# A change to a kernel

A Trainium2 kernel in raw Bass. Each change is traced through the code before it is run; then its result is given, and at the end why.

## The kernel

This version passes the check below. Parts that the changes do not touch are left out, as marked.

~~~python
from contextlib import ExitStack
import numpy as np
import concourse.bass as bass
from concourse import mybir
F32 = mybir.dt.float32
F16 = mybir.dt.float16
BF16 = mybir.dt.bfloat16
U32 = mybir.dt.uint32
I32 = mybir.dt.int32
U8 = mybir.dt.uint8
ALU = mybir.AluOpType
ACTF = mybir.ActivationFunctionType
AX = mybir.AxisListType.X
NB, SQ, D = 32, 64, 512
T = NB * SQ
# ... lines 16 to 18 left out
NC = T // TC
BC = TC // SQ
INTER = 1376
NSLOT, BOT, RDIM, VB = 128, 64, 48, 32
LN_EPS = 1e-5
ISQ = float(1.0 / np.sqrt(np.float32(DH)))
BIG = 1e30
# ... lines 26 to 28 left out
UNITS = [
# ... lines 30 to 33 left out
NU = len(UNITS[0])
# ... lines 35 to 39 left out
    def of(self, key=None, n=1):
        self.count += n
        self.value[key] = self.count
        return self.handle
# ... lines 44 to 51 left out
        self.do, self.real, self.passed = do, real, {}
    def wait_ge(self, signal, key):
        self.wait_count(signal, signal.value[key] if self.real else 0)
# ... lines 55 to 59 left out
def build(nc, din, out):
    ctx = ExitStack()
    with ctx:
# ... lines 63 to 65 left out
        def signal(name):
            s = Signal(ctx.enter_context(nc.semaphore("s_" + name)))
            every.append(s)
            return s
        X = sb("X", [128, T // 128, D], F32)
# ... lines 71 to 76 left out
        CST = sb("CST", [128, 260], F32)
# ... lines 78 to 81 left out
        PB = [ctx.enter_context(nc.psum_tensor(f"PB{i}", [128, 512], F32)) for i in range(8)]
# ... lines 83 to 86 left out
        IDN = CST[:, 0:128]
# ... lines 88 to 90 left out
        def sm(n):
            a = at[0]
            at[0] += n
            assert at[0] <= 960
            return SML[:, a:a + n]
        def words(a, n, dt=F32):
            v = AR[:, a:a + n]
            return v if dt == F32 else v.bitcast(dt)
# ... lines 99 to 144 left out
        def tw(rows, n):
            o = wpos[0]
            wpos[0] += n
            assert wpos[0] <= 4096
            return STG[0:rows, o:o + n]
        WQM = tw(128, 256).rearrange("p (k n) -> p k n", k=4)
        WU1 = tw(128, 512).rearrange("p (k n) -> p k n", k=4)
        AVT = tw(128, 512).rearrange("p (k n) -> p k n", k=4)
        WVD = tw(128, 128).rearrange("p (k n) -> p k n", k=4)
        WRT, AKT = tw(64, 48), tw(64, 128)
        WVU, AV3 = tw(32, 512), tw(128, 512)
# ... lines 156 to 162 stand in the diff
                self.ht = x.rearrange("p (k t) -> p k t", k=4)
                self.qy, self.ug = k[:, 0:512], k[:, 512:1024]
# ... lines 165 to 168 left out
        PLACE = [Place(c) for c in range(NC)]
        LNS, LNM, LNV, LNR, LNC, LNN, LNK = sm(24), sm(8), sm(4), sm(4), sm(4), sm(4), sm(4)
        MXT, SMT, RCT, RSQ, HLF = sm(16), sm(16), sm(16), sm(16), sm(16)
# ... lines 172 to 177 stand in the diff
        SCALED = [("c", c) for c in range(NC)] + [("w", L, g, k) for L in range(2) for g in range(NKV) for k in range(3)] + \
            [("sc", 0), ("sc", 1), ("l1",)]
        PRP = {key: sm(6) for key in SCALED}
# ... lines 181 to 192 left out
        landed = [signal(f"landed{i}") for i in range(8)]
        k_mm, v_mm, q_mm, s_mm, pt_mm, pv_mm, wo_mm, kt_mm, qn_mm, ln_mm = \
            [signal(n) for n in ("k_mm", "v_mm", "q_mm", "s_mm", "pt_mm", "pv_mm", "wo_mm", "kt_mm", "qn_mm", "ln_mm")]
        z_mm, gu_mm, y_mm, t_mm, row_mm, all_mm = [signal(n) for n in ("z_mm", "gu_mm", "y_mm", "t_mm", "row_mm", "all_mm")]
# ... lines 197 to 204 stand in the diff
        at_lo, x_add, ln_eps, ln_x, xt_lo, uq, hf, tab, k_e, k_ms, kt_lo, q_ms, l1_ok, t_dve, fin = \
            [signal(n) for n in ("at_lo", "x_add", "ln_eps", "ln_x", "xt_lo", "uq", "hf", "tab", "k_e", "k_ms", "kt_lo", "q_ms",
                                 "l1_ok", "t_dve", "fin")]
# ... lines 208 to 215 stand in the diff
        def w(L, g, kind):
            return ("w", L, g, kind)
# ... lines 218 to 305 left out
        for c, u in ((0, 27), (1, 29)):
            for v, slot, stage in (
# ... lines 308 to 314 stand in the diff
        plan(1, 30, 9, "t_stats", 2)
        TB_TURN = {0: (2, 3, 1, 6), 1: (2, 3, 1, 6), 2: (6, 7, 6, 7), 3: (6, 7, 6, 7)}
        TB_Q, TB_UP = (1, 1, 1), (2, 2, 6)
# ... lines 318 to 328 stand in the diff
        def plan_f(s, c, slot, *stage):
            SIDE.setdefault(("f", s, c, slot), []).append(stage)
# ... lines 331 to 381 left out
        before = {x: LN_TILES[n - 2] for n, x in enumerate(LN_TILES) if n > 1}
# ... lines 383 to 398 left out
        def sync(sp):
            xv = din["x"].rearrange("(t p) d -> p t d", p=128)
            ov = out.rearrange("(t p) d -> p t d", p=128)
            sp.do.dma_start(CST[:, :], din["const_f"]).then_inc(cst_in.of("cst", 16), 16)
            sp.do.dma_start(SHC[:, :], din["const_u"]).then_inc(sh_in.of("sh", 16), 16)
            held = {}
            for key, areas in LOADS:
                for a in areas:
                    for sig, k in spent(held[a]) if a in held else ():
                        sp.wait_ge(sig, k)
                    held[a] = key
                if key[0] == "x":
                    c = key[1]
                    sp.do.dma_start(X[:, 4 * c:4 * c + 4, :], xv[:, 4 * c:4 * c + 4, :]).then_inc(x_in[c].of(key, 16), 16)
# ... lines 413 to 417 left out
                elif key[0] == "w":
                    _, L, g, kind = key
                    i = areas[0]
                    if key == w(1, 0, 0):
                        sp.wait_ge(pv_mm, (0, NU - 1, 1))
# ... lines 423 to 440 left out
                elif key[0] == "tables":
                    name, n, wd = (("scales_gu", 4, 2752), ("scales_d", 10, 512))[key[1]]
                    sp.do.dma_start(STG[0:n, 0:wd], din[name]).then_inc(landed[0].of(key, 16), 16)
                    name, n, wd, o = (("qzeros_gu", 4, 344, 2752), ("qzeros_d", 10, 64, 512))[key[1]]
                    sp.do.dma_start(STG[0:n, o:o + wd].bitcast(U32), din[name]).then_inc(landed[0].of(key, 16), 16)
# ... lines 446 to 448 left out
                elif key[0] == "gu":
                    s, n = key[1], sum(step_tiles(key[1]))
                    q = AREA[0][:, 0:8 * n].rearrange("p (k f) -> p k f", k=4)
                    for k in range(KT):
                        for j in range(2):
                            sp.do.dma_start(q[:, k, j * n:(j + 1) * n].bitcast(U32),
                                            din["qw_gu"][16 * k:16 * k + 16, j * INTER + 256 * s:j * INTER + 256 * s + n]
                                            .unsqueeze(1).to_broadcast([16, 8, n])).then_inc(landed[0].of(key, 16), 16)
                elif key[0] == "dn":
                    s = key[1]
                    q = AREA[1][:, 0:1024].rearrange("p (j f) -> p j f", j=2)
                    for j, wd in enumerate(step_tiles(s)):
                        sp.do.dma_start(q[0:wd, j, :].bitcast(U32),
                                        din["qw_d"][32 * s + 16 * j:32 * s + 16 * j + wd // 8, :]
                                        .unsqueeze(1).to_broadcast([wd // 8, 8, D])).then_inc(landed[1].of(key, 16), 16)
                elif key[0] == "l1":
                    sp.wait_ge(lo_of(w(1, 0, 2)), (w(1, 0, 2), 3))
# ... lines 466 to 468 left out
                    for half in range(2):
                        sp.do.dma_start(MASK1[64 * half:64 * half + 64, :], din["mask1"]).then_inc(mask1_in.of("mask1", 16), 16)
                else:
                    for dst, src in (
# ... lines 473 to 478 left out
                        (LREL, din["log_rel"].to_broadcast([128, NSLOT])),
                        (BU2, din["bu2"].to_broadcast([128, 1])),
                        (GWT, din["gate_w1"].to_broadcast([128, 1])),
                        (GBT, din["gate_bias"].to_broadcast([128, 1])),
# ... lines 483 to 489 stand in the diff
            emptied = [()] * 8
            def bank(i, *after):
                for sig, key in emptied[i]:
                    pe.wait_ge(sig, key)
                emptied[i] = after
                return PB[i]
# ... lines 496 to 641 left out
            def scale(key, i):
# ... lines 643 to 698 left out
            def down(s, c, t01=(0, 1, 2, 3)):
                tiles, pl, hb = step_tiles(s), place(s), (4 * s + c) % 2
                for j in range(len(tiles)):
                    pe.wait_ge(uq_hi, ("d", s, j))
                    pe.wait_ge(uq_lo, ("d", s, j))
                    pe.wait_ge(h_hi, (s, c, j))
# ... lines 705 to 714 left out
            def tail_setup(part):
                if part == 0:
# ... lines 717 to 724 left out
                    pe.do.transpose(b[0:48, 0:64], WRT, IDN[0:64, 0:64]).then_inc(t_mm.of("wr"), 1)
# ... lines 726 to 771 left out
            def t_lg(c):
                b = bank(TB_LG[c], (t_dve, ("lg", c)))
                pe.wait_ge(t_act, ("u", c))
                for t in range(4):
                    m = pe.do.matmul(b[:, t:t + 1], PLACE[c].ug[:, t * 128:(t + 1) * 128], WU2[:, 0:1], start=True, stop=True)
                m.then_inc(t_mm.of(("lg", c)), 1)
# ... lines 778 to 784 stand in the diff
            def t_mean():
                b = bank(6, (t_dve, "mean"))
                pe.wait_ge(t_act, "log")
# ... lines 788 to 799 stand in the diff
                for k in range(KT):
                    m = pe.do.matmul(b[:, 0:128], WU1[:, k, :], PLACE[3].ht[:, k, tok], start=k == 0, stop=k == 3)
                m.then_inc(t_mm.of(("u", 3, t)), 1)
            def r_q(t):
                b, tok = bank(RB_Q[t], (t_act, ("q", 3, t))), slice(t * 128, (t + 1) * 128)
                pe.wait_ge(t_act, ("ht", 3, t))
                for k in range(KT):
                    m = pe.do.matmul(b[0:64, 0:128], WQM[:, k, :], PLACE[3].ht[:, k, tok], start=k == 0, stop=k == 3)
                m.then_inc(t_mm.of(("q", 3, t)), 1)
            def r_ra(t):
                b, tok = bank(RB_RA[t], (t_dve, ("a", 3, t))), slice(t * 128, (t + 1) * 128)
                pe.wait_ge(t_act, ("q", 3, t))
                pe.do.matmul(b[:, 0:128], PLACE[3].qy[0:64, tok], RKW, start=True, stop=True)
                pe.do.matmul(b[:, 128:256], PLACE[3].qy[0:64, tok], AKT, start=True, stop=True
                             ).then_inc(t_mm.of(("ra", 3, t)), 1)
            def r_lg():
                b = bank(TB_LG[3], (t_dve, ("lg", 3)))
                for t in range(4):
                    pe.wait_ge(t_act, ("u", 3, t))
                    m = pe.do.matmul(b[:, t:t + 1], PLACE[3].ug[:, t * 128:(t + 1) * 128], WU2[:, 0:1], start=True, stop=True)
# ... lines 820 to 826 stand in the diff
                     "t_q": t_q, "t_up": t_up, "t_ra": t_ra, "t_lg": t_lg, "t_turn_w": t_turn_w}
# ... lines 828 to 903 left out
            def last_tail():
                u = NU - 1
                t_out(1, 2)
# ... lines 907 to 919 stand in the diff
                r_ra(0)
                t_turn_tile(3, 3)
                r_up(2)
# ... lines 923 to 945 stand in the diff
            scale(("c", 0), 5)
            scale(w(0, 0, 1), 7)
# ... lines 948 to 992 left out
        def scalar(act):
            copy = ACTF.Copy
            def high(key):
# ... lines 996 to 1010 left out
                if (L, g) == (1, 0):
                    act.wait_ge(wo_mm, (0, NU - 1, 3))
# ... lines 1013 to 1145 left out
            def scale(key, i):
                if key[0] in ("c", "w"):
                    high(key)
            def table_scale(kind, part):
                n, wd, dst = ((4, 2752, SCT), (10, 512, SCD))[kind]
                if part == 3:
# ... lines 1152 to 1154 left out
                    act.do.activation(dst[0:n, :], STG[0:n, 0:wd], copy, scale=inverse(key)[0:n, :]).then_inc(tab_hi.of(kind), 1)
            def unpack_hi(s, k):
# ... lines 1157 to 1159 left out
                if s == 0:
                    act.wait_ge(q_mm, (0, NU - 1, 3))
                elif s == 1:
                    act.wait_ge(wo_mm, (0, NU - 1, 3))
                elif s == 2:
                    act.wait_ge(wo_mm, (0, NU - 1, 3))
                else:
                    act.wait_ge(gu_mm, (s - 2, NC - 1, 1, 1))
                act.do.activation(GUW[pl][0][:, k, 0:2 * n], q, copy).then_inc(uq_hi.of((s, k)), 1)
            def unpack_d(s, j):
# ... lines 1170 to 1172 left out
                if s == 0:
                    act.wait_ge(v_mm, (0, NU - 1, 0))
                elif s <= 2:
                    act.wait_ge(wo_mm, (0, NU - 1, 3))
                else:
                    act.wait_ge(y_mm, (s - 2, NC - 1, 3))
                act.do.activation(DW[pl][0][0:wd, j, :], q, copy).then_inc(uq_hi.of(("d", s, j)), 1)
            def gated(s, c, j):
# ... lines 1181 to 1184 left out
                if i == 0:
                    act.wait_ge(s_mm, (0, NU - 1, 1))
                for key in (("sc", 0), ("factors",)):
                    act.wait_ge(tab, key)
                act.do.activation(SG[j][0:wd, :], PB[2 * j][0:wd, :], ACTF.Silu, scale=power(("sc", 0))[0:wd, :]
                                  ).then_inc(silu_ok.of((s, c, j)), 1)
            def hidden(s, c, j):
# ... lines 1192 to 1195 left out
                elif i == 1:
                    act.wait_ge(pt_mm, (0, NU - 1, 1))
                else:
                    act.wait_ge(q_add, (NU - 1, 1))
                act.do.activation(HB[(4 * s + c) % 2][0][0:wd, j, :], SG[j][0:wd, :], copy).then_inc(h_hi.of((s, c, j)), 1)
            def tail_setup(part):
                if part == 0:
                    act.wait_ge(t_mm, "rk")
                    act.do.activation(RKT, PB[2][0:48, 0:128], copy).then_inc(t_act.of("rk"), 1)
                    act.wait_ge(t_mm, "t1")
                    act.do.activation(T1T, PB[3][0:32, 0:128], copy).then_inc(t_act.of("t1"), 1)
                    act.wait_ge(t_mm, "wr")
                    act.do.activation(WR48, PB[6][0:48, 0:64], copy).then_inc(t_act.of("wr"), 1)
                else:
                    act.wait_ge(t_mm, "av")
                    act.do.activation(AV3, PB[2][:, :], copy).then_inc(t_act.of("av"), 1)
                    act.wait_ge(t_mm, "rkw")
                    act.do.activation(RKW, PB[1][0:64, 0:128], copy).then_inc(t_act.of("rkw"), 1)
# ... lines 1214 to 1222 left out
            def t_q(c):
                act.wait_ge(t_mm, ("q", c))
                act.wait_ge(v_mm, (1, UNIT[1][NKV - 1, c], 1))
                act.do.activation(PLACE[c].qy[0:64, :], PB[TB_Q[c]][0:64, :], copy).then_inc(t_act.of(("q", c)), 1)
            def t_up(c):
# ... lines 1228 to 1235 stand in the diff
            def t_log():
                act.wait_ge(t_dve, ("var", NC - 1))
                act.do.activation(GATE, VAR[:, :], ACTF.Ln, bias=1.0, accum_out=TOT[:, 0:1]).then_inc(t_act.of("log"), 1)
            def t_learned():
                act.wait_ge(t_dve, ("lg", NC - 1))
                act.do.activation(VAR, LGT, ACTF.Exp, scale=-1.0).then_inc(t_act.of("learned"), 1)
            def t_gates():
                act.wait_ge(t_dve, "u")
                act.wait_ge(t_dve, "signs")
                act.do.activation(VAR, GATE, ACTF.Exp, scale=NGW, bias=NGB).then_inc(t_act.of("gate"), 1)
# ... lines 1246 to 1256 stand in the diff
                act.do.activation(PLACE[3].ug[:, tok], PB[RB_UP[t]][:, 0:128], ACTF.Gelu_apprx_tanh, bias=BU1
                                  ).then_inc(t_act.of(("u", 3, t)), 1)
            def r_q(t):
                tok = slice(t * 128, (t + 1) * 128)
                act.wait_ge(t_mm, ("q", 3, t))
# ... lines 1262 to 1269 stand in the diff
                act.wait_ge(t_mm, ("q", 3, t))
                act.do.activation(PLACE[3].w[:, tok], PB[RB_W[t]][:, 0:128], copy).then_inc(t_act.of(("w", 3, t)), 1)
            STAGE = {"scale": scale, "ln_norm": ln_norm, "ln_turn": ln_turn, "sc": table_scale, "unpack_hi": unpack_hi,
                     "unpack_d": unpack_d, "tail_setup": tail_setup, "t_turn": t_turn, "t_q": t_q, "t_up": t_up, "t_exp": t_exp,
# ... lines 1274 to 1352 left out
                weighed(1, u)
            def last_tail():
# ... lines 1355 to 1361 stand in the diff
                r_q(0)
# ... lines 1363 to 1393 stand in the diff
            ln_norm(0, 0, 0)
            values_0(0)
# ... lines 1396 to 1432 left out
        def vector(dve):
# ... lines 1434 to 1441 left out
            def peak(key, i):
                m = PRP[key][0:1, :]
                dve.wait_ge(row_mm, key)
                dve.do.tensor_reduce(m[:, 1:2], PB[i][0:1, 0:128], AX, ALU.max).then_inc(dv.of(), 1)
                small(m[:, 2:3], m[:, 1:2], 2.0 ** -100, 2.0 ** 100, ALU.max, ALU.min)
                small(m[:, 3:4].bitcast(U32), m[:, 2:3].bitcast(U32), 0x7F800000, None, ALU.bitwise_and, ALU.bypass, peak_ok, key)
            def to_scale(key, i, mul=1.0):
# ... lines 1449 to 1452 left out
                dve.do.reciprocal(m[:, 5:6], m[:, 4:5]).then_inc(scale_ok.of(key), 1)
            scaled = set()
            def scale(key, i):
# ... lines 1456 to 1564 left out
            def soft_max_0(u):
                v = [by_batch(SS[:, pair, :]) for pair in range(2)]
                mx = [MXT[:, pair * BC:(pair + 1) * BC] for pair in range(2)]
# ... lines 1568 to 1579 left out
            def soft_max_1(u):
                v = [by_batch(SS[:, pair, :]) for pair in range(2)]
                mx = [MXT[:, pair * BC:(pair + 1) * BC] for pair in range(2)]
# ... lines 1583 to 1633 left out
            def output(L, u, t):
# ... lines 1635 to 1638 left out
                xs = X[:, 4 * c + t, :]
# ... lines 1640 to 1718 left out
                dve.do.tensor_tensor(q, q.bitcast(U32), PB[iz][:, 0:2 * n], ALU.subtract).then_inc(uq.of((s, k, "sub")), 1)
# ... lines 1720 to 1734 left out
            def hidden(s, c, j):
                wd = step_tiles(s)[j]
                dve.wait_ge(silu_ok, (s, c, j))
# ... lines 1738 to 1740 left out
            def down(s, c, t01=(0, 1, 2, 3)):
                dve.wait_ge(tab, ("factors",))
                for t in t01:
                    xs = X[:, 4 * c + t, :]
# ... lines 1745 to 1749 left out
            def l1_setup(part):
# ... lines 1751 to 1753 left out
                if part == 0:
# ... lines 1755 to 1757 left out
                    dve.do.tensor_reduce(m[:, 0:1], wv, AX, ALU.max, apply_absolute_value=True).then_inc(amax.of(("l1",)), 1)
# ... lines 1759 to 1766 left out
            def t_stats_tile(c, t):
# ... lines 1768 to 1770 left out
                dve.do.bn_stats(LNS[:, 6 * t:6 * t + 6], X[:, 4 * c + t, :]).then_inc(dv.of(), 1)
# ... lines 1772 to 1774 left out
            def t_norm_tile(c, t):
                dve.wait_ge(ln_pow, (3, c, t) if c == NC - 1 else (3, c))
                dve.wait_ge(ln_mm, before[3, c, t])
                if (c, t) != (0, 0) and (c, t) != (0, 1):
                    dve.wait_ge(x_add2, before[3, c, t][1:])
                dve.do.tensor_scalar(LNB[:, t % 2, :], X[:, 4 * c + t, :], LNM[:, 2 * t:2 * t + 1], LNR[:, t:t + 1],
                                     ALU.subtract, ALU.mult).then_inc(ln_x.of((3, c, t)), 1)
# ... lines 1782 to 1791 left out
            def t_ra(c):
# ... lines 1793 to 1801 left out
                dve.do.scalar_tensor_tensor(p.a, PB[TB_A[c]][:, :].rearrange("p (t n) -> p t n", t=4), 0.125, lrel,
                                            ALU.mult, ALU.add).then_inc(t_dve.of(("a", c)), 1)
# ... lines 1804 to 1807 left out
            def t_top(c):
                p, m8 = PLACE[c], M8[:, 32 * (c % 2):32 * (c % 2) + 32]
                dve.wait_ge(t_dve, ("r", c))
                for t in range(4):
# ... lines 1812 to 1841 stand in the diff
            def t_mean():
                dve.wait_ge(t_mm, "mean")
                step(TOT[:, 1:2], PB[6][:, 0:1], 1.0 / T, 1e-6, ALU.mult, ALU.add, "mean")
                dve.wait_ge(t_dve, "mean")
                dve.do.reciprocal(TOT[:, 2:3], TOT[:, 1:2]).then_inc(t_dve.of(), 1)
                dve.wait_ge(t_act, "log")
# ... lines 1848 to 1853 left out
            def one_over(key):
                dve.wait_ge(t_act, key)
                dve.do.tensor_scalar(VAR, VAR, 1e30, 1.0, ALU.min, ALU.add).then_inc(t_dve.of(), 1)
                dve.wait_count(t_dve, t_dve.count)
                dve.do.reciprocal(VAR, VAR).then_inc(t_dve.of((key, "sigmoid")), 1)
                dve.wait_ge(t_dve, (key, "sigmoid"))
            def t_gates():
                one_over("learned")
                dve.wait_ge(t_dve, "gate0")
                dve.do.scalar_tensor_tensor(GATE, VAR, 2.5, GATE, ALU.mult, ALU.add).then_inc(t_dve.of(), 1)
                step(GATE, GATE, 0.0, 5.0, ALU.max, ALU.min)
                step(GATE, GATE, 0.5, 1.0 / 1.5, ALU.subtract, ALU.mult)
                step(GATE, GATE, 0.0, 1.0, ALU.max, ALU.min, "u")
# ... lines 1867 to 1883 stand in the diff
                dve.wait_ge(t_mm, ("u", 3, t))
                dve.wait_ge(t_mm, ("ra", 3, t))
                dve.do.scalar_tensor_tensor(p.r[:, t, :], PB[RB_RA[t]][:, 0:128], float(1.0 / np.sqrt(np.float32(RDIM))), LREL,
                                            ALU.mult, ALU.add).then_inc(t_dve.of(("r", 3, t)), 1)
# ... lines 1888 to 1923 stand in the diff
                        STAGE[name](*a)
# ... lines 1925 to 2017 left out
            def last_tail():
                u = NU - 1
                t_pick(2)
                t_exp(2)
                output(1, u, 0)
                t_stats_tile(3, 0)
# ... lines 2024 to 2030 stand in the diff
                output(1, u, 3)
                t_stats_tile(3, 3)
                t_norm_tile(3, 2)
                t_norm_tile(3, 3)
# ... lines 2035 to 2061 stand in the diff
            dve.do.memset(ROW1, 1.0).then_inc(ones_ok.of("row"), 1)
            dve.do.memset(LNC[:, :], -0.5).then_inc(ones_ok.of("lnc"), 1)
# ... lines 2064 to 2132 left out
        def gpsimd(pool):
# ... lines 2134 to 2151 left out
            def turned_k(u):
# ... lines 2153 to 2158 left out
                pool.do.tensor_tensor(KF, KF, KR, ALU.add).then_inc(k_add.of(u), 1)
            def turned_q(u, h):
                rt = by_batch(RT[h])
                pool.wait_ge(q_rot, (u, h))
                pool.do.tensor_tensor(rt, rt, SINT.unsqueeze(1).to_broadcast([128, BC, SQ]), ALU.mult).then_inc(q_sin.of((u, h)), 1)
            def queries_0(u, h):
                pool.wait_ge(q_sin, (u, h))
                pool.wait_ge(q_cos, (u, h))
                pool.do.tensor_tensor(M1[h], M1[h], RT[h], ALU.add).then_inc(q_add.of((u, h)), 1)
# ... lines 2168 to 2173 left out
            def keys_1(u):
# ... lines 2175 to 2177 left out
                pool.do.tensor_tensor(RSK[:, :], KSS[:, :], HLF[:, 0:4], ALU.pow).then_inc(k_pow.of(u), 1)
                pool.wait_ge(k_pow, u)
                pool.wait_ge(k_e, (u, 1))
                pool.do.tensor_tensor(kf, kf, RSK[:, :].unsqueeze(2).to_broadcast([128, 4, 128]), ALU.mult).then_inc(k_mul.of(u), 1)
            def queries_1(u, h):
                pool.wait_ge(q_sq, (u, h))
                if u > 0:
                    pool.wait_ge(qn_mm, u - 1)
                pool.do.tensor_tensor(head_of(SQL, h), by_batch(M1[h]), head_of(SQH, h), ALU.subtract).then_inc(sql.of((u, h)), 1)
            def norm_q(u):
                pool.wait_ge(q_ms, u)
                pool.do.tensor_tensor(RSQ[:, :], RSQ[:, :], HLF[:, :], ALU.pow).then_inc(q_pow.of(u), 1)
# ... lines 2190 to 2197 left out
            def unpack_hi(s, k):
                n, pl = sum(step_tiles(s)), place(s)
                q = AREA[0][:, 0:8 * n].rearrange("p (k f) -> p k f", k=4)[:, k, :]
                pool.wait_ge(uq_hi, (s, k))
                pool.do.tensor_tensor(GUW[pl][1][:, k, 0:2 * n], q, GUW[pl][0][:, k, 0:2 * n], ALU.subtract
                                      ).then_inc(uq_lo.of((s, k)), 1)
            def unpack_d(s, j):
                wd, pl = step_tiles(s)[j], place(s)
                q = AREA[1][:, 0:1024].rearrange("p (j f) -> p j f", j=2)[0:wd, j, :]
                pool.wait_ge(uq_hi, ("d", s, j))
                pool.do.tensor_tensor(DW[pl][1][0:wd, j, :], q, DW[pl][0][0:wd, j, :], ALU.subtract
                                      ).then_inc(uq_lo.of(("d", s, j)), 1)
            def hidden(s, c, j):
                hb, wd = HB[(4 * s + c) % 2], step_tiles(s)[j]
                pool.wait_ge(h_hi, (s, c, j))
# ... lines 2213 to 2219 left out
            def t_norm_tile(c, t):
                xs = X[:, 4 * c + t, :]
                pool.wait_ge(ln_x, (3, c, t))
                pool.do.tensor_tensor(xs, xs, LNB[:, t % 2, :], ALU.add).then_inc(x_add2.of((c, t)), 1)
# ... lines 2224 to 2234 stand in the diff
                for name, *a in SIDE.get(where, ()):
                    if name in STAGE:
# ... lines 2237 to 2253 left out
            def units(L):
                for u in range(NU - 1):
# ... lines 2256 to 2260 left out
                    if (L, u) == (1, 24):
                        pool.wait_ge(lo_of(w(1, NKV - 1, 2)), (w(1, NKV - 1, 2), 3))
                        pool.do.memset(ALL1, 1.0).then_inc(tail_one.of("ones"), 1)
# ... lines 2264 to 2282 left out
            def last_tail():
# ... lines 2284 to 2286 left out
                t_stats_tile(3, 2)
                t_norm_tile(3, 1)
# ... lines 2289 to 2296 stand in the diff
                turned_q(0, h)
                queries_0(0, h)
# ... lines 2299 to 2374 left out
~~~

## The check

Each version is built for the chip and then run in the instruction-level simulator with its race detector on. The run must end, and the outputs must be finite and agree with the reference within bounds. A version can fail by a data race, a semaphore race, a deadlock, NaN or inf, wrong values, a read of memory that it has not written, or a refusal by the build. The simulator fills memory that was never written with NaN and refuses most reads of bytes that still belong to an earlier tile. The race detector takes semaphore waits and drains, with what follows from them, as order. Queue order serves between TensorE's matmuls and transposes, except in the row-tile case below; on another engine it does not order a compute instruction's write after an earlier compute instruction's read, whatever the distance. It also counts as data races, when nothing orders them, two engines on one PSUM bank and 32-partition quadrant, reads included; two matmuls from different row tiles of one tiling mode into one bank and quadrant; and two Pool instructions in which different Q7 cores both read or both write the same 16 partitions, the cores being counted from each operand's start partition. A wait on an engine's compute instruction covers its earlier compute instructions. Most reads of SBUF or PSUM bytes last written under another tensor's name are refused, padding included.

## Change 1, to the kernel above

~~~diff
--- before.py
+++ after.py
@@ -156,7 +156,7 @@
         T1T, RKT, WR48, RKW = tw(32, 128), tw(48, 128), tw(48, 64), tw(64, 128)
         WU2, BU1, LREL, BU2, GWT, GBT = tw(128, 2), tw(128, 1), tw(128, 128), tw(128, 1), tw(128, 1), tw(128, 1)
         ALL1, NGW, NGB = tw(128, 128), tw(128, 1), tw(128, 1)
-        M8, MX4, SM4, RC4 = tw(128, 64), tw(128, 4), tw(128, 4), tw(128, 4)
+        M8 = tw(128, 64)
         class Place:
             def __init__(self, c):
                 x, k = [b[:, c * 4096:(c + 1) * 4096].bitcast(F32) for b in (XTB, CTB)]
@@ -172,6 +172,7 @@
         KSS, RSK, PWN = sm(4), sm(4), sm(4)
         CH, CY, IDXN = sm(1), sm(1), sm(2)
         VAR, LGT, GATE, TOT = sm(16), sm(16), sm(16), sm(4)
+        NMX, SUMS, RCS, GR = sm(16), sm(16), sm(16), sm(16)
         CO = sm(2 * 2 * NU)
         ECO = sm(2 * 2 * NKV)
         ROW1 = sm(128)
@@ -197,8 +198,8 @@
         w_hi, w_sc, c_hi, k_rot, v_hi, exp_ok, q_rot, q_hi, kt_hi, pt_hi, at_hi, xt_hi = \
             [signal(n) for n in ("w_hi", "w_sc", "c_hi", "k_rot", "v_hi", "exp_ok", "q_rot", "q_hi", "kt_hi", "pt_hi",
                                  "at_hi", "xt_hi")]
-        k_sq, q_sq, tab_hi, uq_hi, silu_ok, h_hi, t_act, x_scaled = \
-            [signal(n) for n in ("k_sq", "q_sq", "tab_hi", "uq_hi", "silu_ok", "h_hi", "t_act", "x_scaled")]
+        k_sq, q_sq, tab_hi, uq_hi, silu_ok, h_hi, t_act, x_out = \
+            [signal(n) for n in ("k_sq", "q_sq", "tab_hi", "uq_hi", "silu_ok", "h_hi", "t_act", "x_out")]
         dv, amax, peak_ok, scale_ok, w_lo, c_lo, mask_ok, co_ok, s_out, s_sub, rcp, k_cos, v_lo, q_cos, q_lo, pt_lo = \
             [signal(n) for n in ("dv", "amax", "peak_ok", "scale_ok", "w_lo", "c_lo", "mask_ok", "co_ok", "s_out", "s_sub", "rcp", "k_cos",
                                  "v_lo", "q_cos", "q_lo", "pt_lo")]
@@ -208,8 +209,8 @@
         ones_ok, w_lop, ln_rs, ln_pow, k_sin, k_add, p_n, q_sin, q_add, tab_z, uq_lo, h_lo = \
             [signal(n) for n in ("ones_ok", "w_lop", "ln_rs", "ln_pow", "k_sin", "k_add", "p_n", "q_sin", "q_add",
                                  "tab_z", "uq_lo", "h_lo")]
-        k_pow, k_mul, sql, q_pow, x_add2, tail_one, x_out = \
-            [signal(n) for n in ("k_pow", "k_mul", "sql", "q_pow", "x_add2", "tail_one", "x_out")]
+        k_pow, k_mul, sql, q_pow, x_add2, tail_one = \
+            [signal(n) for n in ("k_pow", "k_mul", "sql", "q_pow", "x_add2", "tail_one")]
         BY_POOL = {("w", 1, 0, 0), ("w", 1, 0, 1), ("w", 1, 0, 2), ("w", 1, 1, 0), ("w", 1, 1, 1), ("w", 1, 1, 2)}
         def lo_of(key):
             return w_lop if key in BY_POOL else w_lo
@@ -308,7 +309,7 @@
                 (u - 1, 9, ("t_stats", c)), (u, 1, ("t_norm", c, 0)), (u, 3, ("t_turn", c, 0)), (u, 4, ("t_norm", c, 1)),
                 (u, 6, ("t_turn", c, 1)), (u, 8, ("t_q", c)), (u + 1, 1, ("t_up", c)),
                 (u + 1, 3, ("t_ra", c)), (u + 1, 4, ("t_lg", c)), (u + 1, 5, ("t_top", c)), (u + 1, 6, ("t_pick", c)),
-                (u + 1, 7, ("t_exp", c)), (u + 1, 8, ("t_w", c)),
+                (u + 1, 7, ("t_exp", c)),
             ):
                 plan(1, v, slot, *stage)
         plan(1, 30, 5, "t_turn_w", 0)
@@ -318,11 +319,11 @@
         TB_R, TB_A, TB_LG, TB_W = (2, 2, 7), (3, 3, 1), (6, 6, 4, 1), (1, 2, 4)
         TB_OUT = {0: (2, 3, 2, 3), 1: (0, 1, 5, 5), 2: (6, 3, 6, 3), 3: (1, 5, 0, 2)}
         RB_UP, RB_Q, RB_RA, RB_W = (1, 4, 1, 4), (3, 5, 3, 5), (0, 2, 0, 2), (7, 4, 7, 4)
-        BY_TWO = [(c, t) for c in range(3) for t in (0, 2)]
-        BY_DVE = [(c, t) for c in range(3) for t in (1, 3)]
-        OUT_ORDER = []
-        for i in range(6):
-            OUT_ORDER += [BY_DVE[i], BY_TWO[i]]
+        BY_PE = [(0, 0), (0, 2), (1, 0), (1, 2)]
+        BY_DVE = [(c, t) for c in range(3) for t in range(4) if (c, t) not in BY_PE]
+        SUM_BANK = {x: (7, 4)[i % 2] for i, x in enumerate(BY_PE)}
+        DIAG = {x: words(128 * i, 128) for i, x in enumerate(BY_PE)}
+        OUT_ORDER = [(0, 1), (0, 3), (0, 0), (1, 1), (1, 3), (0, 2), (2, 0), (1, 0), (2, 1), (2, 2), (1, 2), (2, 3)]
         OUT_ORDER += [(3, t) for t in range(4)]
         def result(c, t):
             return CTB[:, c * 4096 + 1024 * t:c * 4096 + 1024 * t + 1024].bitcast(F32)
@@ -483,7 +484,7 @@
                     ):
                         sp.do.dma_start(dst, src).then_inc(tail_in.of("tail", 16), 16)
             for c, t in OUT_ORDER:
-                sp.wait_ge(*((x_out, (c, t)) if (c, t) in BY_TWO else (fin, (c, t))))
+                sp.wait_ge(*((x_out, (c, t)) if (c, t) in BY_PE else (fin, (c, t))))
                 sp.do.dma_start(ov[:, 4 * c + t, :], X[:, 4 * c + t, :]).then_inc(out_done.of("out", 16), 16)
             sp.wait_ge(out_done, "out")
         def tensor(pe):
@@ -778,7 +779,7 @@
             def t_turn_w(c):
                 p = PLACE[c]
                 b = bank(TB_W[c], (t_act, ("w", c)))
-                pe.wait_ge(t_dve, ("w", c))
+                pe.wait_ge(t_act, ("exp", c))
                 for t in range(4):
                     m = pe.do.transpose(b[:, t * 128:(t + 1) * 128], p.a[:, t, :], IDN)
                 m.then_inc(t_mm.of(("w", c)), 1)
@@ -788,12 +789,18 @@
                 pe.wait_ge(tail_one, "ones")
                 pe.do.matmul(b[:, 0:1], ALL1, TOT[:, 0:1], start=True, stop=True).then_inc(t_mm.of("mean"), 1)
             def t_out(c, t):
-                taken = (t_act, ("res", c, t)) if c < 3 else (fin, (c, t))
+                taken = (t_act, ("res", c, t)) if c < 2 else (fin, (c, t))
                 b = bank(TB_OUT[c][t], taken)
                 pe.wait_ge(t_act, ("w", c) if c < 3 else ("w", c, t))
                 pe.wait_ge(t_act, "av")
                 pe.do.matmul(b[:, :], PLACE[c].w[:, t * 128:(t + 1) * 128], AV3, start=True, stop=True
                              ).then_inc(t_mm.of(("out", c, t)), 1)
+            def t_sum(c, t):
+                b = bank(SUM_BANK[c, t], (x_out, (c, t)))
+                pe.wait_ge(x_add2, (c, t))
+                pe.do.matmul(b[:, :], IDN, X[:, 4 * c + t, :], start=True, stop=False)
+                pe.wait_ge(t_act, ("diag", c, t))
+                pe.do.matmul(b[:, :], DIAG[c, t], result(c, t), start=False, stop=True).then_inc(t_mm.of(("sum", c, t)), 1)
             def r_up(t):
                 b, tok = bank(RB_UP[t], (t_act, ("u", 3, t))), slice(t * 128, (t + 1) * 128)
                 pe.wait_ge(t_act, ("ht", 3, t))
@@ -820,7 +827,7 @@
                 m.then_inc(t_mm.of(("lg", 3)), 1)
             def r_turn_w(t):
                 b = bank(RB_W[t], (t_act, ("w", 3, t)))
-                pe.wait_ge(t_dve, ("w", 3, t))
+                pe.wait_ge(t_act, ("exp", 3, t))
                 pe.do.transpose(b[:, 0:128], PLACE[3].a[:, t, :], IDN).then_inc(t_mm.of(("w", 3, t)), 1)
             STAGE = {"peak": peak, "scale": scale, "sc": table_scale,
                      "ln_turn": ln_turn, "unpack": unpack, "unpack_d": unpack_d, "tail_setup": tail_setup, "t_turn": t_turn,
@@ -907,13 +914,13 @@
                 output(1, u, 0)
                 output(1, u, 1)
                 t_out(1, 3)
-                t_turn_w(2)
                 output(1, u, 2)
                 t_turn_tile(3, 0)
                 output(1, u, 3)
                 t_turn_tile(3, 1)
                 r_up(0)
                 r_q(0)
+                t_turn_w(2)
                 t_turn_tile(3, 2)
                 r_up(1)
                 r_q(1)
@@ -923,23 +930,27 @@
                 r_q(2)
                 r_ra(1)
                 r_up(3)
+                r_q(3)
+                r_ra(2)
+                r_lg()
+                r_ra(3)
                 t_mean()
-                r_q(3)
-                r_lg()
-                r_ra(2)
                 t_out(2, 0)
-                r_ra(3)
+                t_out(2, 1)
                 r_turn_w(0)
-                t_out(2, 1)
                 r_turn_w(1)
-                t_out(2, 2)
-                t_out(2, 3)
                 t_out(3, 0)
                 t_out(3, 1)
                 r_turn_w(2)
+                t_sum(*BY_PE[0])
+                r_turn_w(3)
+                t_out(2, 2)
+                t_sum(*BY_PE[1])
+                t_out(2, 3)
                 t_out(3, 2)
-                r_turn_w(3)
                 t_out(3, 3)
+                t_sum(*BY_PE[2])
+                t_sum(*BY_PE[3])
             keep_warm(12, 0)
             peak(("c", 0), 4)
             peak(w(0, 0, 1), 6)
@@ -1228,8 +1239,11 @@
                 act.wait_ge(t_mm, ("u", c))
                 act.do.activation(PLACE[c].ug, PB[TB_UP[c]][:, :], ACTF.Gelu_apprx_tanh, bias=BU1).then_inc(t_act.of(("u", c)), 1)
             def t_exp(c):
-                act.wait_ge(t_dve, ("sub", c))
-                act.do.activation(PLACE[c].a, PLACE[c].a, ACTF.Exp).then_inc(t_act.of(("exp", c)), 1)
+                act.wait_ge(t_dve, ("max", c))
+                for t in range(4):
+                    n = 4 * c + t
+                    act.do.activation(PLACE[c].a[:, t, :], PLACE[c].a[:, t, :], ACTF.Exp, bias=NMX[:, n:n + 1],
+                                      accum_out=SUMS[:, n:n + 1]).then_inc(t_act.of(("exp", c)), 1)
             def t_turn_w(c):
                 act.wait_ge(t_mm, ("w", c))
                 act.do.activation(PLACE[c].w, PB[TB_W[c]][:, :], copy).then_inc(t_act.of(("w", c)), 1)
@@ -1246,11 +1260,14 @@
             def t_out(c, t):
                 act.wait_ge(t_mm, ("out", c, t))
                 act.do.activation(result(c, t), PB[TB_OUT[c][t]][:, :], copy).then_inc(t_act.of(("res", c, t)), 1)
-            def t_scaled(c, t):
-                act.wait_ge(t_dve, "gates")
-                act.wait_ge(t_act, ("res", c, t))
-                act.do.activation(result(c, t), result(c, t), copy, scale=GATE[:, 4 * c + t:4 * c + t + 1]
-                                  ).then_inc(x_scaled.of((c, t)), 1)
+            def t_sum(c, t):
+                n = 4 * c + t
+                act.wait_ge(t_dve, "gr")
+                act.wait_ge(s_mm, (1, NU - 1, 1))
+                act.do.activation(DIAG[c, t], IDN, copy, scale=GR[:, n:n + 1]).then_inc(t_act.of(("diag", c, t)), 1)
+            def t_sum_out(c, t):
+                act.wait_ge(t_mm, ("sum", c, t))
+                act.do.activation(X[:, 4 * c + t, :], PB[SUM_BANK[c, t]][:, :], copy).then_inc(x_out.of((c, t)), 1)
             def r_up(t):
                 tok = slice(t * 128, (t + 1) * 128)
                 act.wait_ge(t_mm, ("u", 3, t))
@@ -1262,8 +1279,9 @@
                 act.wait_ge(v_mm, (1, NU - 1, 1))
                 act.do.activation(PLACE[3].qy[0:64, tok], PB[RB_Q[t]][0:64, 0:128], copy).then_inc(t_act.of(("q", 3, t)), 1)
             def r_exp(t):
-                act.wait_ge(t_dve, ("sub", 3, t))
-                act.do.activation(PLACE[3].a[:, t, :], PLACE[3].a[:, t, :], ACTF.Exp).then_inc(t_act.of(("exp", 3, t)), 1)
+                act.wait_ge(t_dve, ("max", 3, t))
+                act.do.activation(PLACE[3].a[:, t, :], PLACE[3].a[:, t, :], ACTF.Exp, bias=NMX[:, 12 + t:13 + t],
+                                  accum_out=SUMS[:, 12 + t:13 + t]).then_inc(t_act.of(("exp", 3, t)), 1)
             def r_turn_w(t):
                 tok = slice(t * 128, (t + 1) * 128)
                 act.wait_ge(t_mm, ("w", 3, t))
@@ -1355,7 +1373,6 @@
                 t_exp(2)
                 t_out(1, 2)
                 t_out(1, 3)
-                t_turn_w(2)
                 t_turn_tile(3, 0)
                 t_turn_tile(3, 1)
                 r_up(0)
@@ -1363,31 +1380,27 @@
                 t_turn_tile(3, 2)
                 r_up(1)
                 r_q(1)
-                t_log()
+                t_turn_w(2)
                 t_turn_tile(3, 3)
                 r_up(2)
                 r_q(2)
                 r_up(3)
                 r_q(3)
+                t_log()
+                t_learned()
                 r_exp(0)
-                t_out(2, 0)
-                t_learned()
                 r_exp(1)
                 r_turn_w(0)
+                r_turn_w(1)
                 t_gates()
-                t_out(2, 1)
-                r_turn_w(1)
                 r_exp(2)
-                t_out(2, 2)
-                t_scaled(*BY_TWO[0])
                 r_turn_w(2)
-                t_scaled(*BY_TWO[1])
                 r_exp(3)
-                t_out(2, 3)
-                t_scaled(*BY_TWO[2])
+                for c, t in BY_PE:
+                    t_sum(c, t)
                 r_turn_w(3)
-                for c, t in BY_TWO[3:]:
-                    t_scaled(c, t)
+                for c, t in BY_PE:
+                    t_sum_out(c, t)
             high(("c", 0))
             high(w(0, 0, 1))
             turned_k(0)
@@ -1812,30 +1825,23 @@
                     dve.do.max(m8[:, 8 * t:8 * t + 8], p.r[:, t, :]).then_inc(t_dve.of(("top", c, t)), 1)
                 for t in range(4):
                     dve.wait_ge(t_dve, ("top", c, t))
-                    dve.do.match_replace(p.r2[:, t, :], m8[:, 8 * t:8 * t + 8], p.r[:, t, :], -3e38).then_inc(t_dve.of(("cut", c)), 1)
+                    dve.do.match_replace(p.r2[:, t, :], m8[:, 8 * t:8 * t + 8], p.r[:, t, :], BIG).then_inc(t_dve.of(("cut", c)), 1)
             def t_pick(c):
                 p = PLACE[c]
                 dve.wait_ge(t_dve, ("cut", c))
-                dve.do.tensor_tensor(p.s, p.r2, p.r, ALU.is_equal).then_inc(t_dve.of(("rest", c)), 1)
-                dve.wait_ge(t_dve, ("rest", c))
                 dve.wait_ge(t_dve, ("a", c))
-                dve.do.scalar_tensor_tensor(p.a, p.s, -BIG, p.a, ALU.mult, ALU.add).then_inc(t_dve.of(("pick", c)), 1)
+                dve.do.scalar_tensor_tensor(p.a, p.r2, BIG, p.a, ALU.subtract, ALU.add).then_inc(t_dve.of(("pick", c)), 1)
             def t_exp(c):
-                p = PLACE[c]
                 dve.wait_ge(t_dve, ("pick", c))
-                dve.do.tensor_reduce(MX4, p.a, AX, ALU.max).then_inc(t_dve.of(("max", c)), 1)
-                dve.wait_ge(t_dve, ("max", c))
-                dve.do.tensor_tensor(p.a, p.a, MX4.unsqueeze(2).to_broadcast([128, 4, NSLOT]), ALU.subtract
-                                     ).then_inc(t_dve.of(("sub", c)), 1)
-            def t_w(c):
-                p = PLACE[c]
-                dve.wait_ge(t_act, ("exp", c))
-                dve.do.tensor_reduce(SM4, p.a, AX, ALU.add).then_inc(t_dve.of(("sum", c)), 1)
-                dve.wait_ge(t_dve, ("sum", c))
-                dve.do.reciprocal(RC4, SM4).then_inc(t_dve.of(("rec", c)), 1)
-                dve.wait_ge(t_dve, ("rec", c))
-                dve.do.tensor_tensor(p.a, p.a, RC4.unsqueeze(2).to_broadcast([128, 4, NSLOT]), ALU.mult
-                                     ).then_inc(t_dve.of(("w", c)), 1)
+                dve.do.tensor_reduce(NMX[:, 4 * c:4 * c + 4], PLACE[c].a, AX, ALU.max, negate=True).then_inc(t_dve.of(("max", c)), 1)
+            def t_sums():
+                dve.wait_ge(t_act, ("exp", 2))
+                dve.do.reciprocal(RCS[:, 0:12], SUMS[:, 0:12]).then_inc(t_dve.of("rcs"), 1)
+            def r_sums():
+                dve.wait_ge(t_act, ("exp", 3, 3))
+                dve.do.reciprocal(RCS[:, 12:16], SUMS[:, 12:16]).then_inc(t_dve.of(("rcs", 3)), 1)
+                dve.wait_ge(t_dve, ("rcs", 3))
+                dve.do.tensor_tensor(GR[:, 12:16], GATE[:, 12:16], RCS[:, 12:16], ALU.mult).then_inc(t_dve.of(("gr", 3)), 1)
             def step(o, a, s1, s2, op0, op1, key=None):
                 dve.wait_count(t_dve, t_dve.count)
                 dve.do.tensor_scalar(o, a, s1, s2, op0, op1).then_inc(t_dve.of(key), 1)
@@ -1867,17 +1873,20 @@
             def t_gated():
                 one_over("gate")
                 dve.do.scalar_tensor_tensor(GATE, VAR, 0.05, VAR, ALU.is_ge, ALU.mult).then_inc(t_dve.of("gates"), 1)
+                dve.wait_ge(t_dve, "gates")
+                dve.wait_ge(t_dve, "rcs")
+                dve.do.tensor_tensor(GR[:, 0:12], GATE[:, 0:12], RCS[:, 0:12], ALU.mult).then_inc(t_dve.of("gr"), 1)
             def t_out(c, t):
                 xs = X[:, 4 * c + t, :]
-                dve.wait_ge(t_dve, "gates")
-                if c < 3:
+                dve.wait_ge(t_dve, "gr" if c < 3 else ("gr", 3))
+                if c < 2:
                     dve.wait_ge(t_act, ("res", c, t))
                     res = result(c, t)
                 else:
                     dve.wait_ge(t_mm, ("out", c, t))
                     res = PB[TB_OUT[c][t]][:, :]
                 dve.wait_ge(x_add2, (c, t))
-                dve.do.scalar_tensor_tensor(xs, res, GATE[:, 4 * c + t:4 * c + t + 1], xs, ALU.mult, ALU.add
+                dve.do.scalar_tensor_tensor(xs, res, GR[:, 4 * c + t:4 * c + t + 1], xs, ALU.mult, ALU.add
                                             ).then_inc(fin.of((c, t)), 1)
             def r_ra(t):
                 p = PLACE[3]
@@ -1888,36 +1897,24 @@
                 dve.do.scalar_tensor_tensor(p.a[:, t, :], PB[RB_RA[t]][:, 128:256], 0.125, LREL, ALU.mult, ALU.add
                                             ).then_inc(t_dve.of(("a", 3, t)), 1)
             def r_pick(t):
-                p, m8, mx = PLACE[3], M8[:, 32 + 8 * t:40 + 8 * t], MX4[:, t:t + 1]
+                p, m8, mx = PLACE[3], M8[:, 32 + 8 * t:40 + 8 * t], NMX[:, 12 + t:13 + t]
                 dve.wait_ge(t_dve, ("r", 3, t))
                 dve.do.max(m8, p.r[:, t, :]).then_inc(t_dve.of(("top", 3, t)), 1)
                 dve.wait_ge(t_dve, ("top", 3, t))
-                dve.do.match_replace(p.r2[:, t, :], m8, p.r[:, t, :], -3e38).then_inc(t_dve.of(("cut", 3, t)), 1)
+                dve.do.match_replace(p.r2[:, t, :], m8, p.r[:, t, :], BIG).then_inc(t_dve.of(("cut", 3, t)), 1)
                 dve.wait_ge(t_dve, ("cut", 3, t))
-                dve.do.tensor_tensor(p.s[:, t, :], p.r2[:, t, :], p.r[:, t, :], ALU.is_equal).then_inc(t_dve.of(("rest", 3, t)), 1)
-                dve.wait_ge(t_dve, ("rest", 3, t))
                 dve.wait_ge(t_dve, ("a", 3, t))
-                dve.do.scalar_tensor_tensor(p.a[:, t, :], p.s[:, t, :], -BIG, p.a[:, t, :], ALU.mult, ALU.add
+                dve.do.scalar_tensor_tensor(p.a[:, t, :], p.r2[:, t, :], BIG, p.a[:, t, :], ALU.subtract, ALU.add
                                             ).then_inc(t_dve.of(("pick", 3, t)), 1)
                 dve.wait_ge(t_dve, ("pick", 3, t))
-                dve.do.tensor_reduce(mx, p.a[:, t, :], AX, ALU.max).then_inc(t_dve.of(("max", 3, t)), 1)
-                dve.wait_ge(t_dve, ("max", 3, t))
-                dve.do.tensor_scalar(p.a[:, t, :], p.a[:, t, :], mx, None, ALU.subtract).then_inc(t_dve.of(("sub", 3, t)), 1)
-            def r_w(t):
-                p, sm, rc = PLACE[3], SM4[:, t:t + 1], RC4[:, t:t + 1]
-                dve.wait_ge(t_act, ("exp", 3, t))
-                dve.do.tensor_reduce(sm, p.a[:, t, :], AX, ALU.add).then_inc(t_dve.of(("sum", 3, t)), 1)
-                dve.wait_ge(t_dve, ("sum", 3, t))
-                dve.do.reciprocal(rc, sm).then_inc(t_dve.of(("rec", 3, t)), 1)
-                dve.wait_ge(t_dve, ("rec", 3, t))
-                dve.do.tensor_scalar(p.a[:, t, :], p.a[:, t, :], rc, None, ALU.mult).then_inc(t_dve.of(("w", 3, t)), 1)
+                dve.do.tensor_reduce(mx, p.a[:, t, :], AX, ALU.max, negate=True).then_inc(t_dve.of(("max", 3, t)), 1)
             def r_lg():
                 dve.wait_ge(t_mm, ("lg", 3))
                 dve.do.tensor_scalar(LGT[:, 12:16], PB[TB_LG[3]][:, 0:4], BU2, -80.0, ALU.add, ALU.max).then_inc(t_dve.of(("lg", 3)), 1)
             STAGE = {"amax": largest, "peak": peak, "scale": scale, "low": low, "ln_stats": ln_stats, "ln_low": ln_low,
                      "sc": table_scale, "zp": table_zeros, "gi": table_groups, "unpack": unpack, "unpack_d": unpack_d,
                      "l1_setup": l1_setup, "mask": mask, "tail_setup": tail_setup, "t_stats": t_stats, "t_norm": t_norm, "t_q": t_var, "t_ra": t_ra, "t_lg": t_lg,
-                     "t_top": t_top, "t_pick": t_pick, "t_exp": t_exp, "t_w": t_w}
+                     "t_top": t_top, "t_pick": t_pick, "t_exp": t_exp}
             def side(*where):
                 for name, *a in SIDE.get(where, ()):
                     if name in STAGE:
@@ -2024,7 +2021,6 @@
                 output(1, u, 1)
                 t_norm_tile(3, 0)
                 t_stats_tile(3, 1)
-                t_w(2)
                 output(1, u, 2)
                 t_norm_tile(3, 1)
                 t_stats_tile(3, 2)
@@ -2035,27 +2031,29 @@
                 t_var(3)
                 r_ra(0)
                 r_pick(0)
+                t_sums()
                 r_ra(1)
                 r_pick(1)
+                r_lg()
+                r_ra(2)
                 t_mean()
-                r_ra(2)
-                r_lg()
-                r_w(0)
+                t_gates()
                 r_pick(2)
-                t_gates()
-                r_w(1)
+                r_ra(3)
                 t_gated()
-                r_ra(3)
                 r_pick(3)
-                t_out(*BY_DVE[0])
-                r_w(2)
-                t_out(*BY_DVE[1])
-                t_out(*BY_DVE[2])
-                r_w(3)
-                for c, t in BY_DVE[3:]:
-                    t_out(c, t)
-                for t in range(4):
-                    t_out(3, t)
+                for c, t in BY_DVE:
+                    if c < 2:
+                        t_out(c, t)
+                t_out(2, 0)
+                t_out(2, 1)
+                r_sums()
+                t_out(3, 0)
+                t_out(3, 1)
+                t_out(2, 2)
+                t_out(2, 3)
+                t_out(3, 2)
+                t_out(3, 3)
             dve.do.memset(ONEB[:, :], 1.0).then_inc(ones_ok.of("ones"), 1)
             dve.wait_ge(cst_in, "cst")
             dve.do.tensor_scalar(IDB[:, :], IDN, 1.0, None, ALU.mult).then_inc(ones_ok.of("id"), 1)
@@ -2224,11 +2222,6 @@
             def t_norm(c, half):
                 t_norm_tile(c, 2 * half)
                 t_norm_tile(c, 2 * half + 1)
-            def t_out(c, t):
-                xs = X[:, 4 * c + t, :]
-                pool.wait_ge(x_scaled, (c, t))
-                pool.wait_ge(x_add2, (c, t))
-                pool.do.tensor_tensor(xs, xs, result(c, t), ALU.add).then_inc(x_out.of((c, t)), 1)
             STAGE = {"low": low, "ln_stats": ln_stats, "sc": table_scale, "unpack_hi": unpack_hi,
                      "unpack_d": unpack_d, "t_stats": t_stats, "t_norm": t_norm}
             def side(*where):
@@ -2289,8 +2282,6 @@
                 t_stats_tile(3, 3)
                 t_norm_tile(3, 2)
                 t_norm_tile(3, 3)
-                for c, t in BY_TWO:
-                    t_out(c, t)
             ln_stats(0, 0)
             turned_k(0)
             for h in range(4):
~~~

### Trace

1. Hunks in order.
 - `M8 = tw(128, 64)` stays; MX4, SM4 and RC4 go. NMX, SUMS, RCS, GR come from `sm(16)`.
 - Signals: `x_scaled` goes, and `x_out` moves to the scalar group.
 - The plan loses `("t_w", c)`. BY_PE, BY_DVE, SUM_BANK (7, 4), DIAG (`words(128*i, 128)`) and OUT_ORDER are new.
 - sync waits `x_out` for BY_PE.
 - PE: `t_turn_w`/`r_turn_w` wait on exp. `t_out` releases c = 2 through `fin`. `t_sum` is new. The order of `last_tail` changes.
 - ACT: exp takes bias NMX and accumulates into SUMS. `t_sum` and `t_sum_out` replace `t_scaled`. `t_turn_w(2)` moves later, as do `t_log` and `t_learned`.
 - DVE: match_replace writes BIG, and pick becomes one instruction. The max is negated. `t_sums`, `r_sums` and GR are new, and the order changes.
 - Pool: `t_out` is gone.

2. SML space. The printed draws are 52 (LN), 80 (MXT to HLF), 12, 4, 52 and the new 64. PRP, CO, ECO and ROW1 follow. The values of NU and NKV are not printed. With 32 units and 8 groups they give 330 + 128 + 32 + 128, so the printed draws total 882 under the assert of 960. Further `sm` calls may stand in left out lines, so the total is not fully formed; nothing printed breaks it.

3. Does the new selection give the same numbers? `match_replace(p.r2, m8, p.r, BIG)` puts BIG at the eight maxima. `scalar_tensor_tensor(p.a, p.r2, BIG, p.a, ALU.subtract, ALU.add)` is (r2 − BIG) + a. At a picked slot this is exactly 0 + a. Elsewhere r − 1e30 is finite, about −1e30. Exp of that plus NMX is 0, as under the former `-BIG` product. The values hold.

4. Is 1/sum applied once? p.a now stays unnormalised, the transpose and the AV3 product are linear in each row, and GR = GATE × RCS scales rows at the end. For c = 0, `DIAG` = IDN × GR[:, n] per partition, so DIAG.T @ result scales row p by GR[p]. IDN.T @ X adds X, with `start=True, stop=False` first and `start=False` second in the same bank. The sums of c = 0..2 are read in `t_sums` after `t_act ("exp", 2)`, which covers earlier ACT instructions. The algebra holds.

5. New ACT operands: bias `NMX[:, n:n+1]` and scale `GR[:, n:n+1]` are [128,1] pointer operands, and the Trainium skill ("ScalarE: Activation LUTs") gives ACTIVATE both, plus an accumulator output. NMX is written by the reduce under `("max", c)` and the exp waits on that. For chunk 3, `r_pick(t)` writes column 12+t and `r_exp(t)` waits `("max", 3, t)`.

6. Banks on PE at the new order, with the tables RB_UP (1,4,1,4), RB_Q (3,5,3,5), RB_RA (0,2,0,2), TB_W (1,2,4), TB_TURN[3] (6,7,6,7), RB_W (7,4,7,4). `bank(i, *after)` first waits on every entry of `emptied[i]`, then stores `after`. The sequence after `t_turn_tile(3, 1)` is:
 - `r_up(0)`: bank 1.
 - `r_q(0)`: bank 3.
 - `t_turn_w(2)`: `bank(TB_W[2], (t_act, ("w", 2)))` is bank 4, so `emptied[4]` becomes `(t_act, ("w", 2))`.
 - `t_turn_tile(3, 2)`: TB_TURN[3][2], bank 6.
 - `r_up(1)`: `bank(RB_UP[1], ...)`, bank 4 again. PE waits for `t_act` to reach the value of `("w", 2)`.

7. Does ACT reach its `t_turn_w(2)` without PE's `r_up(1)`? The ACT order printed in the two adjoining hunks is `t_turn_tile(3, 0)`, `t_turn_tile(3, 1)`, `r_up(0)`, `r_q(0)`, `t_turn_tile(3, 2)`, `r_up(1)`, `r_q(1)`, `t_turn_w(2)`, `t_turn_tile(3, 3)`.
 - ACT `r_up(1)` begins with `act.wait_ge(t_mm, ("u", 3, 1))`.
 - That key is issued by PE `r_up(1)` at `m.then_inc(t_mm.of(("u", 3, t)), 1)`, after its bank wait.
 - `t_act ("w", 2)` is issued by ACT `t_turn_w(2)`, after its `r_up(1)`.
 PE waits on ACT, and ACT waits on PE.

8. Can the cycle be opened? One way would be another use of bank 4 between the two on PE. Only `t_turn_tile(3, 2)` stands there, on bank 6, and any use of bank 4 would itself wait `("w", 2)`. Another way would be `t_act` reaching the count by other increments. `of` returns the running count at the point of issue, and all `t_act` increments come from ACT in its order, so `r_up(1)`'s own increment counts before `("w", 2)`. The value cannot be met while ACT stands at `r_up(1)`. A third way would be `t_turn_w(2)` being planned elsewhere on ACT. The old ACT call stood in this `last_tail` before `t_turn_tile(3, 0)`, which answered the old PE call placed before `t_turn_tile(3, 0)`. The change takes it out and puts it after `r_q(1)`. The cycle stays closed.

9. Does anything stop the run sooner? PE `t_turn_w(2)` itself needs `("exp", 2)`. ACT's `t_exp(2)` comes first in its tail and waits `("max", 2)`, which DVE's `t_pick(2)` and `t_exp(2)` give at the head of its own. Of its calls in the tail before this point DVE only loses `t_w(2)`, and its instructions there do not depend on PE's `r_up(1)`. The exps of chunks 0 and 1 run earlier with the same bias pattern, and their sums land in separate SUMS columns, so no overwrite shows.

10. The remaining places, briefly. PE's `t_out(2, 2)` on bank 6 waits `fin (2, 0)`, and DVE runs `t_out(2, 0)` after `t_gated`, without needing that PE instruction. DVE's `r_sums` needs ACT `r_exp(3)`, whose own wait is `("max", 3, 3)`. ACT's `r_turn_w(3)` needs PE's `r_turn_w(3)` on bank 4; `t_sum(0, 0)` before it on bank 7 waits on `r_turn_w(2)`'s copy and the diag, both earlier on ACT. `r_turn_w(3)` waits on `r_turn_w(1)`'s copy. `t_sum(0, 2)` waits on `r_turn_w(3)`'s copy, and `t_sum(1, 0)` on `x_out (0, 0)`, which ACT gives from `t_sum_out` in order. None of these closes a cycle. DIAG overlies AR words whose earlier readers are in left out lines; `s_mm (1, NU - 1, 1)` is the printed guard.

11. Weighing. The algebra and operands hold as far as printed. One fault is certain on every schedule: bank 4 is held by `t_turn_w(2)` on PE, while ACT empties it only after an activation that needs PE's next use of bank 4. DVE then runs dry behind `t_mm`, and the output waits never end. The forecast is a deadlock in the last tail of layer 1.

Verdict before the run: it deadlocks (chance of passing: 3 in 100).

### Result

The version deadlocked.

~~~text
DeadlockException: Deadlock detected!
simulate(): machine quiescent with 64 timeline(s) still parked — deadlock:
  core 0 I-21514: parked on SemWait { wait: SyncWait { sync_type: semaphore, id: 151, ant_name: Some("s_t_act"), wait_mode: sem_ge_imm, wait_value: Some(53), wait_reg: None }, receive_overhead_ns: 29 }
  core 0 I-25584: parked on SemWait { wait: SyncWait { sync_type: semaphore, id: 130, ant_name: Some("s_t_mm"), wait_mode: sem_ge_imm, wait_value: Some(34), wait_reg: None }, receive_overhead_ns: 8 }
[cut]
~~~

## Trying a fix

Steps 6 to 8 found this cycle. The `s_t_act` wait for 53 is likely PE's bank 4 wait for `("w", 2)`, and the `s_t_mm` wait for 34 ACT's for `("u", 3, 1)`; the message is cut. ACT's `t_turn_w(2)` must precede `r_up(1)`, matching PE.

~~~diff
--- before.py
+++ after.py
@@ -1253,4 +1253,5 @@
             def t_learned():
                 act.wait_ge(t_dve, ("lg", NC - 1))
+                act.wait_ge(t_act, "log")
                 act.do.activation(VAR, LGT, ACTF.Exp, scale=-1.0).then_inc(t_act.of("learned"), 1)
             def t_gates():
@@ -1378,8 +1379,8 @@
                 r_up(0)
                 r_q(0)
+                t_turn_w(2)
                 t_turn_tile(3, 2)
                 r_up(1)
                 r_q(1)
-                t_turn_w(2)
                 t_turn_tile(3, 3)
                 r_up(2)
~~~

ACT now empties bank 4 needing only PE's earlier `t_turn_w(2)`, so the cycle opens. The deadlock hid a race: `t_learned` overwrites `VAR`, which `t_log` reads, and the change took away what ordered them through PE's `t_mean`. The added wait on `"log"` restores that order and cannot block, since ACT issues `t_log` first. The remaining risk is the `DIAG` words, whose earlier readers stand in left-out lines. Chance of passing: 83 in 100.

The patched version passed the check.

The pass confirms that the deadlock is gone; it was not run on a chip. The scalar move cures it and gives up only the place after `r_q(1)` that the change gave the scalar call. "Must precede `r_up(1)`" holds only while the tensor order is kept: the tensor call could instead follow its own `r_up(1)`, which was not run. Tying 53 and 34 to those waits leans on counts in left-out lines. The added wait on `"log"` was not tested alone, so its need is unproven by a run.

## Why change 1 failed

The deciding rule comes from the code: `bank` waits for the previous user's release. Before the change both queues ran `t_turn_w(2)` before `t_turn_tile(3, 0)`, and so no cycle formed on bank 4. A chip would hang too, because these are semaphore waits in the program; the Trainium skill ("Debugging Trainium Hangs") names unsatisfiable waits as a cause.

The trace in hindsight. The forecast was right, decided by steps 6 and 7. Step 8 is false in "`of` returns the running count": `of` stores the count in `self.value[key]` and returns `self.handle`; the conclusion stands. Step 1 is false on two points: `t_learned` moves earlier, from after `r_exp(0)` and `t_out(2, 0)` to before `r_exp(0)`, and `BY_DVE` and `OUT_ORDER` are redefined, not new.

Step 10 looked for cycles and at the `DIAG` words, and missed a likely second fault, not run on its own. `t_log` reads `VAR` and `t_learned` writes it, both on the scalar engine, where by the check's rule queue order does not order a write after an earlier read. The old vector order ran `t_mean`, which waits on `"log"`, before `r_lg`, so `("lg", NC - 1)` carried that order, as did the wait in `t_out(2, 0)`. The change puts `r_lg` first, `t_out(2, 0)` off the scalar queue, and PE's `t_mean` behind its `r_q(3)` and `r_lg`.

Step 2 rested on unprinted `NU` and `NKV`; its sum of 882 recounts. The readers of the `DIAG` words in step 10 stay on left-out lines; the passing run raises no complaint there.

To carry over. When a PSUM stage is moved on any queue, list the uses of its bank on the filling queue and on every emptying queue, and check that no release waits, itself or through an earlier instruction of its queue, for that bank's next fill.
